# A change to a kernel

A Trainium2 kernel in raw Bass. Each change is traced through the code before it is run; then its result is given, and at the end why.

## The inputs

From the reference program:

~~~python
kernel_name = 'mk_adaln_d1_jaxref_r8_da27e5'
~~~

The reference program's inputs, by name, type and shape:

~~~text
L0_attn_x: float32 [32, 256, 128]
L0_attn_in_proj_w: float32 [256, 128]
L0_attn_in_proj_b: float32 [256]
L0_attn_conv_w: float32 [128, 1, 4]
L0_attn_conv_b: float32 [128]
L0_attn_A_log: float32 [128, 32]
L0_attn_B_w: float32 [32, 128]
L0_attn_B_b: float32 [32]
L0_attn_C_w: float32 [32, 128]
L0_attn_C_b: float32 [32]
L0_attn_dt_w: float32 [128, 128]
L0_attn_dt_b: float32 [128]
L0_attn_out_w: float32 [128, 128]
L0_attn_out_b: float32 [128]
L0_attn_ln_g: float32 [128]
L0_attn_ln_beta: float32 [128]
L0_ffn_Wg: float32 [128, 8]
L0_ffn_Wu: float32 [8, 128, 256]
L0_ffn_Wd: float32 [8, 256, 128]
L0_ffn_W1: float32 [128, 256]
L0_ffn_W2: float32 [256, 128]
L0_c: float32 [32, 128]
L0_wmod: float32 [128, 768]
~~~

## The kernel

This version passes the check below. Parts that the changes do not touch are left out, as marked.

~~~python
from contextlib import ExitStack
import numpy as np
# ... lines 3 to 8 stand in the diff
NB, L, D, N, K = 32, 256, 128, 32, 4
F, E, MOD = 256, 8, 6
P = 128
T = 16
TOK = T * NB
NT = TOK // P
SPT = P // NB
CH = L // T
BQ = P // N
BG = NB // BQ
# ... lines 19 to 24 stand in the diff
GATE_MIN = 0.25
# ... lines 26 to 33 stand in the diff
    (6, "c", "ffn", "down3"),
    (7, "a", "prep", "z"), (7, "c", "ffn", "down4"),
    (8, "a", "prep", "dt"), (8, "b", "prep", "b"), (8, "c", "ffn", "down5"),
    (9, "a", "prep", "c0"),
    (10, "a", "prep", "dtx0"),
# ... lines 39 to 41 left out
STAGES = ("prep", "scan", "post", "ffn")
# ... lines 43 to 52 left out
def work_count(name, c):
    n = 0
    for _, _, stage, use in WORK:
        n += active(stage, c)
        if use == name:
            return work_before(c) + n
    raise KeyError(name)
# ... lines 60 to 66 left out
def adaln_block(nc, x, in_w, in_b, conv_w, conv_b, a_log, b_w, b_b, c_w, c_b, dt_w, dt_b, out_w, out_b,
                ln_g, ln_beta, wg, wu, wd, c_t, wmod, out):
    ctx = ExitStack()
    with ctx:
        def sb(name, shape, dt=F32):
            return ctx.enter_context(nc.sbuf_tensor(name, shape, dt))
        def ps(name, shape):
            return ctx.enter_context(nc.psum_tensor(name, shape, F32))
        def sem(name):
# ... lines 76 to 94 stand in the diff
        g_row = sb("g_row", [P, D])
        beta_row = sb("beta_row", [P, D])
        ident = sb("ident", [P, P])
        shift_a = sb("shift_a", [P, 1, D])
        scale_a = sb("scale_a", [P, 1, D])
        gate_g = sb("gate_g", [P, 1, D])
        gate_beta = sb("gate_beta", [P, 1, D])
# ... lines 102 to 110 stand in the diff
        zero_t = sb("zero_t", [P, 1])
        iota_e = sb("iota_e", [P, 1, E])
        x_in = sb("x_in", [P, NT + 1, D])
        bn1 = sb("bn1", [P, NT + 1, 6])
# ... lines 115 to 141 stand in the diff
        mv2 = sb("mv2", [P, NT, 2])
        ve2 = sb("ve2", [P, NT])
        rstd2 = sb("rstd2", [P, NT])
# ... lines 145 to 152 left out
        lg = sb("lg", [P, NT, E])
        top_v = sb("top_v", [P, NT, 8])
        top_i = sb("top_i", [P, NT, 8], U32)
        top_f = sb("top_f", [P, NT, 2])
        rt = sb("rt", [P, 4, NT])
# ... lines 158 to 170 stand in the diff
        ffn_in = sem("ffn_in")
        ident_set = sem("ident_set")
        diag_set = sem("diag_set")
# ... lines 174 to 176 left out
        set_up = sem("set_up")
        a_exp = sem("a_exp")
        started = sem("started")
        work_full = sem("work_full")
        work_read = sem("work_read")
# ... lines 182 to 185 left out
        xn_done = sem("xn_done")
        h_scaled = sem("h_scaled")
        h_done = sem("h_done")
        h_res_done = sem("h_res_done")
        conv_step = sem("conv_step")
        xs_done = sem("xs_done")
        dt_exp_done = sem("dt_exp_done")
# ... lines 193 to 207 stand in the diff
        rstd2_done = sem("rstd2_done")
        on_done = sem("on_done")
# ... lines 210 to 222 left out
        kept = sem("kept")
        final_step = sem("final_step")
# ... lines 225 to 231 stand in the diff
        x_steps = x.rearrange("b (c j t) d -> c t b j d", c=CH, t=SPT)
        out_steps = out.rearrange("b (c j t) d -> c t b j d", c=CH, t=SPT)
        LOADS = 16 * (SPT + 1)
        MOVES = 16 * SPT
        def rows(t):
            return slice(t * NB, (t + 1) * NB)
# ... lines 238 to 240 left out
        def _(sp):
# ... lines 242 to 253 left out
            def body(c):
# ... lines 255 to 257 left out
                if active("scan", c):
                    if not isinstance(c, int) or c >= 1:
                        sp.wait_ge(x2_step, 3 * c)
                    for t in range(SPT):
                        sp.dma_start(x_res[rows(t), :, :], x_steps[c, t]).then_inc(x_res_loaded, 16)
# ... lines 263 to 283 stand in the diff
            def inverse_root(var, ve, rstd, n, mv_done, ve_done, rstd_done, q, per):
                pool.wait_ge(mv_done, per * (q + 1))
                nc.gpsimd.tensor_tensor(ve[:, :], var, eps_t[:, 0:1].broadcast_to([P, n]), ALU.add).then_inc(ve_done, 1)
# ... lines 287 to 302 stand in the diff
                for k in range(T):
                    if k == 0 and ffn:
                        q = c - 2
                        pool.wait_ge(x2_step, 3 * (q + 1))
                        if later or q >= 1:
                            pool.wait_ge(final_step, 2 * q)
                        nc.gpsimd.tensor_tensor(x2_keep[:, :, :], x2[:, :, :],
                                                zero_t[:, 0:1].unsqueeze(2).broadcast_to([P, NT, D]), ALU.add).then_inc(kept, 1)
                    if k == 1 and prep:
# ... lines 312 to 321 stand in the diff
                                                ALU.add).then_inc(h_done, 1)
                    if k == 2 and post:
# ... lines 324 to 331 stand in the diff
                            nc.gpsimd.tensor_tensor(o[:, :, :], o[:, :, :], gate_g[:, :, :].broadcast_to([P, NT, D]),
                                                    ALU.mult).then_inc(x2_step, 1)
                            pool.wait_ge(x2_step, 3 * q + 1)
                            nc.gpsimd.tensor_tensor(o[:, :, :], o[:, :, :], gate_beta[:, :, :].broadcast_to([P, NT, D]),
                                                    ALU.add).then_inc(x2_step, 1)
# ... lines 337 to 341 left out
                            nc.gpsimd.tensor_tensor(x2[:, :, :], o[:, :, :], x_res[:, :, :], ALU.add).then_inc(x2_step, 1)
                    if k == 4 and prep:
                        q = c + 1
                        pool.wait_ge(work_read, work_count("xc_next", c))
                        if later or q >= 1:
# ... lines 347 to 353 stand in the diff
                            nc.gpsimd.tensor_tensor(dst[:, :], xc[:, tap * NB:tap * NB + TOK],
                                                    conv_w_sb[:, tap:tap + 1].broadcast_to([P, TOK]), ALU.mult)\
# ... lines 356 to 362 stand in the diff
                    if k == 5 and post:
                        q = c - 1
                        inverse_root(mv3[:, :, 1], ve3, rstd3, NT, mv3_done, ve3_done, rstd3_done, q, NT)
                    if k == 6 and prep:
                        q = c + 1
                        if later or q >= 2:
                            pool.wait_ge(work_read, work_count("proj", c))
                        settle()
# ... lines 371 to 378 stand in the diff
                            nc.gpsimd.tensor_tensor(h2[:, :, :], h2[:, :, :], scale_b[:, :, :].broadcast_to([P, NT, D]),
                                                    ALU.mult).then_inc(h2_step, 1)
                            pool.wait_ge(h2_step, 2 * q + 1)
                            nc.gpsimd.tensor_tensor(h2[:, :, :], h2[:, :, :], shift_b[:, :, :].broadcast_to([P, NT, D]),
                                                    ALU.add).then_inc(h2_step, 1)
                    if k == 9 and prep:
                        q = c + 1
                        pool.wait_ge(dt_done, q + 1)
# ... lines 387 to 396 stand in the diff
                            pool.wait_ge(work_read, work_count(f"down{e}", c))
                            if e >= 2:
                                pool.wait_ge(acc_step, E * q + e - 1)
                            nc.gpsimd.tensor_tensor(acc[:, :, :], acc[:, :, :],
                                                    scaled[:, e % 2, :].rearrange("p (j d) -> p j d", j=NT),
                                                    ALU.add).then_inc(acc_step, 1)
# ... lines 403 to 415 stand in the diff
        def _(act):
            for i, (dst, src) in enumerate(params):
                if i % 2 == 1:
                    act.dma_start(dst, src).then_inc(params_in, 16)
# ... lines 420 to 424 left out
            def settle():
                act.wait_ge(started, 1)
            def full(name, c):
                act.wait_ge(work_full, work_count(name, c))
            def decays(half, q, n0, n1):
# ... lines 430 to 433 left out
                for n in range(n0, n1):
                    nc.scalar.activation(decay[:, half * HT:(half + 1) * HT, :, n],
                                         dt[:, half * HT * NB:(half + 1) * HT * NB].rearrange("p (t b) -> p t b", b=NB),
                                         ACT.Exp, scale=neg_a[:, n:n + 1]).then_inc(decay_made[half], 1)
            def gelu(e, q):
                for f in range(FT):
                    act.wait_ge(up_done[f], EX * q + e + 1)
                    if f == 0 and (e >= HBUF or not isinstance(q, int) or q >= 1):
# ... lines 442 to 462 stand in the diff
                            nc.scalar.activation(h_t[:, 0:TOK], work[:, :], ACT.Copy).then_inc(work_read, 1)
                            full("turn_next", c)
                            nc.scalar.activation(h_t[:, TOK:], work[:, 0:NB], ACT.Copy).then_inc(work_read, 1)
                        if scan:
                            decays(1, c, 0, 11)
                    if k == 3:
                        if prep:
# ... lines 470 to 472 left out
                            nc.scalar.activation(xc[:, 2 * NB:2 * NB + TOK], work[:, :], ACT.Identity,
                                                 bias=in_b_sb[:, 0:1]).then_inc(work_read, 1)
                        if scan:
                            decays(1, c, 11, 22)
                    if k == 4 and scan:
                        decays(1, c, 22, N)
                    if k == 7 and prep:
# ... lines 480 to 486 stand in the diff
                        act.wait_ge(conv_step, 2 * K * q + 2 * K - 1)
                        if later or q >= 1:
                            act.wait_ge(work_full, work_count("c1", c))
                            act.wait_ge(dtx_done, q)
                        nc.scalar.activation(xs[:, :], cv[:, :], ACT.Silu, bias=conv_b_sb[:, 0:1]).then_inc(xs_done, 1)
                    if k == 8 and prep:
# ... lines 493 to 510 stand in the diff
                        decays(0, c + 1, 22, N)
                    if k == 15 and post:
                        q = c - 1
                        full("turn2", c)
# ... lines 515 to 520 stand in the diff
            nc.vector.memset(x_in[:, NT, :], 0.0).then_inc(set_up, 1)
            dve.wait_ge(params_in, 16 * len(params))
            nc.vector.tensor_scalar(neg_a[:, :], neg_a[:, :], -5.0, 2.0, ALU.max, ALU.min).then_inc(set_up, 1)
            nc.vector.memset(edge[:, :], 1.0).then_inc(set_up, 1)
            nc.vector.memset(group_mask[:, :], 0.0).then_inc(set_up, 1)
            dve.wait_ge(set_up, 4)
            nc.vector.memset(edge[:, CH - 1:CH], 0.0).then_inc(set_up, 1)
            for i in range(BQ):
                nc.vector.memset(group_mask[i * N:(i + 1) * N, i:i + 1], 1.0).then_inc(set_up, 1)
            nc.vector.memset(eps_t[:, :], EPS).then_inc(set_up, 1)
            nc.vector.memset(minus_half[:, :], -0.5).then_inc(set_up, 1)
# ... lines 532 to 540 stand in the diff
            dve.wait_ge(mod_ready, 1)
            sa, ca, ga, sb_ = (up_ps[0][:, i * D:(i + 1) * D] for i in range(4))
            cb, gb = (up_ps[1][:, i * D:(i + 1) * D] for i in range(2))
            nc.vector.tensor_copy(shift_a[:, 0, :], sa).then_inc(set_up, 1)
# ... lines 545 to 563 left out
            def settle():
                dve.wait_ge(started, 1)
# ... lines 566 to 571 left out
            def normalise(dst, src, mv, rstd, tiles, done):
                for j in range(tiles):
                    nc.vector.tensor_scalar(dst[:, j, :], src[:, j, :], mv[:, j, 0:1], rstd[:, j:j + 1],
                                            ALU.subtract, ALU.mult).then_inc(done, 1)
            def full(name, c):
# ... lines 577 to 601 stand in the diff
                later = not isinstance(c, int)
                for k in range(T):
                    if scan:
                        scan_step(k, c)
                    if k == 0:
                        if scan:
                            full("c1", c)
                            if later or c >= 1:
                                dve.wait_ge(y_done, T * c)
# ... lines 611 to 621 stand in the diff
                            moments(x_in, bn1, mv1, NT + 1, mv1_done)
                    if k == 1:
                        if post:
# ... lines 625 to 629 left out
                            settle()
                            nc.vector.tensor_tensor(o[:, :, :].rearrange("p j d -> p (j d)"), work[:, :],
                                                    h_res[:, q % 2, :], ALU.add).then_inc(work_read, 1)
                        if prep:
# ... lines 634 to 641 stand in the diff
                    if k == 2 and post:
                        q = c - 1
                        dve.wait_ge(rstd2_done, q + 1)
                        normalise(o, o, mv2, rstd2, NT, on_done)
# ... lines 646 to 664 left out
                    if k == 8 and prep:
                        q = c + 1
                        full("dt", c)
                        if later or q >= 1:
# ... lines 669 to 679 stand in the diff
                        if later or q >= 1:
                            dve.wait_ge(decay_made[1], N * q)
                            dve.wait_ge(dtx_done, q)
                        nc.vector.tensor_scalar(dt[:, :], dt_raw[:, :], DT_MIN, DT_MAX, ALU.max, ALU.min).then_inc(dt_done, 1)
# ... lines 684 to 687 left out
                    if ffn:
                        for e in range(EX):
                            if DOWN_AT[e] == k:
                                q = c - 2
# ... lines 692 to 698 stand in the diff
                                    if e >= 3:
                                        dve.wait_ge(acc_step, E * q + e - 2)
# ... lines 701 to 738 left out
        def _(pe):
            pe.wait_ge(cond_ready, 1)
            nc.tensor.matmul(up_ps[0][:, :], cond[:, :], wmod_sb[:, 0:4 * D], start=True, stop=True)
# ... lines 742 to 747 stand in the diff
                    pe.wait_ge(work_read, count)
            def turn_decays(k, q):
                n = T * q + k
                if k % HT == 0:
# ... lines 752 to 754 left out
                for g in range(BG):
                    last = nc.tensor.transpose(decay_ps[:, g, :],
                                               decay[:, k, g * BQ:(g + 1) * BQ, :].rearrange("p b n -> p (b n)"), ident[:, :])
# ... lines 758 to 777 stand in the diff
                pe.wait_ge(state_done, n + 1)
# ... lines 779 to 791 stand in the diff
                    last = nc.tensor.transpose(work[:, i * P:(i + 1) * P], src(j), ident[:, :])
                return last
            def use(name, c):
# ... lines 795 to 803 stand in the diff
                    half = int(name[-1]) * TOK // 2
                    last = nc.tensor.matmul(work[:, 0:TOK // 2], c_w_sb[:, :], xs[:, half:half + TOK // 2], start=True, stop=True)
                elif name == "turn":
                    pe.wait_ge(h_done, c + 2)
                    last = turn(lambda j: h[:, j, :], range(NT))
                elif name == "turn_next":
                    last = turn(lambda j: h[:, j, :], [NT])
                elif name == "xc":
                    last = nc.tensor.matmul(work[:, :], in_w_sb[:, 0:D], h_t[:, 0:TOK], start=True, stop=True)
                elif name == "xc_next":
                    last = nc.tensor.matmul(work[:, 0:NB], in_w_sb[:, 0:D], h_t[:, TOK:], start=True, stop=True)
                elif name == "z":
                    last = nc.tensor.matmul(work[:, :], in_w_sb[:, D:], h_t[:, 0:TOK], start=True, stop=True)
                elif name == "dt":
# ... lines 818 to 828 stand in the diff
                elif name == "turn2":
                    pe.wait_ge(h2_step, 2 * c)
                    last = turn(lambda j: h2[:, j, :], range(NT))
                elif name == "logits":
                    for j in range(NT):
                        last = nc.tensor.matmul(work[:, j * E:(j + 1) * E], h2_t[:, j * P:(j + 1) * P], wg_sb[:, :],
                                                start=True, stop=True)
                else:
# ... lines 837 to 839 left out
                    for j in range(NT):
                        for f in range(FT):
                            last = nc.tensor.matmul(work[:, j * D:(j + 1) * D], hid[:, e % HBUF, f, j * P:(j + 1) * P],
# ... lines 843 to 848 left out
            def up(e, q):
                for f in range(FT):
                    if e >= 1 or not isinstance(q, int) or q >= 1:
                        pe.wait_ge(gelu_done[f], EX * q + e)
                    nc.tensor.matmul(up_ps[f][:, :], wu_sb[:, e, f * P:(f + 1) * P], h2_t[:, :], start=True, stop=True)\
                      .then_inc(up_done[f], 1)
            def body(c):
                prep, scan, post, ffn = (active(s, c) for s in STAGES)
                for k in range(T):
# ... lines 858 to 860 left out
                    elif k == 0 and active("scan", c - 1 if isinstance(c, int) else c):
                        read_out(T - 1, c - 1)
                    if ffn:
                        if k == 0:
                            if isinstance(c, int) and c == 2:
# ... lines 866 to 872 stand in the diff
                        turn_decays(k + 1, c)
                        make_inputs(k + 1, c)
# ... lines 875 to 880 stand in the diff
        "out_b", "ln_g", "ln_beta", "wg", "wu", "wd", "c_t", "wmod"]
def kernel(**inputs):
# ... lines 883 to 885 left out
    def rows_of(v):
        return np.broadcast_to(v, (P, v.shape[0]))
    laid = {
        "x": g["attn_x"],
        "in_w": g["attn_in_proj_w"].T,
        "in_b": g["attn_in_proj_b"].reshape(2, D).T,
# ... lines 892 to 899 stand in the diff
        "dt_b": g["attn_dt_b"].reshape(D, 1),
        "out_w": g["attn_out_w"].T,
        "out_b": rows_of(g["attn_out_b"]),
        "ln_g": rows_of(g["attn_ln_g"]),
# ... lines 904 to 907 left out
        "c_t": np.tile(g["c"].T, (1, SPT)),
# ... lines 909 to 920 left out
~~~

## The check

Each version is built for the chip and then run in the instruction-level simulator with its race detector on. The run must end, and the outputs must be finite and agree with the reference within bounds. A version can fail by a data race, a semaphore race, a deadlock, NaN or inf, wrong values, a read of memory that it has not written, or a refusal by the build. The simulator fills memory that was never written with NaN and refuses most reads of bytes that still belong to an earlier tile. The race detector takes semaphore waits and drains, with what follows from them, as order. Queue order serves between TensorE's matmuls and transposes, except in the row-tile case below; on another engine it does not order a compute instruction's write after an earlier compute instruction's read, whatever the distance. It also counts as data races, when nothing orders them, two engines on one PSUM bank and 32-partition quadrant, reads included; two matmuls from different row tiles of one tiling mode into one bank and quadrant; and two Pool instructions in which different Q7 cores both read or both write the same 16 partitions, the cores being counted from each operand's start partition. A wait on an engine's compute instruction covers its earlier compute instructions. Most reads of SBUF or PSUM bytes last written under another tensor's name are refused, padding included.

## Change 1, to the kernel above

~~~diff
--- before.py
+++ after.py
@@ -3,6 +3,7 @@
 import concourse.bass as bass
 from concourse import mybir
 F32 = mybir.dt.float32
+BF16 = mybir.dt.bfloat16
 U32 = mybir.dt.uint32
 ALU = mybir.AluOpType
 ACT = mybir.ActivationFunctionType
@@ -19,6 +20,8 @@
 HT = T // 2
 FT = F // P
 EX = E + 1
+PARTS = 3
+GV = 4
 HBUF = 3
 CLIP, EPS = 10.0, 1e-5
 DT_MIN, DT_MAX, DT_IN_MAX = 0.001, 0.2, 20.0
@@ -26,8 +29,8 @@
 UP_AT = (0, 0, 1, 5, 5, 6, 10, 10, 11)
 DOWN_AT = (1, 2, 3, 6, 7, 8, 11, 12, 13)
 WORK = [
-    (0, "a", "scan", "dtx1"), (0, "c", "scan", "c1"),
-    (1, "a", "post", "proj"), (1, "c", "ffn", "down0"),
+    (0, "a", "scan", "dtx1"), (0, "b", "scan", "c1"), (0, "c", "post", "turn_y"),
+    (1, "b", "post", "proj"), (1, "c", "ffn", "down0"),
     (2, "a", "prep", "turn"), (2, "b", "prep", "turn_next"), (2, "c", "ffn", "down1"),
     (3, "a", "prep", "xc"), (3, "c", "ffn", "down2"),
     (4, "a", "prep", "xc_next"),
@@ -76,19 +79,18 @@
             return ctx.enter_context(nc.semaphore(name))
         in_w_sb = sb("in_w_sb", [P, 2 * D])
         dt_w_sb = sb("dt_w_sb", [P, D])
-        b_w_sb = sb("b_w_sb", [P, N])
+        b_w_sb = sb("b_w_sb", [P, BQ * N])
         c_w_sb = sb("c_w_sb", [P, BQ * N])
         out_w_sb = sb("out_w_sb", [P, D])
         wg_sb = sb("wg_sb", [P, E])
         wu_sb = sb("wu_sb", [P, EX, F])
         wd_sb = sb("wd_sb", [P, EX, FT, D])
-        wmod_sb = sb("wmod_sb", [P, MOD * D])
         cond = sb("cond", [P, P])
         in_b_sb = sb("in_b_sb", [P, 2])
         conv_w_sb = sb("conv_w_sb", [P, K])
         conv_b_sb = sb("conv_b_sb", [P, 1])
         neg_a = sb("neg_a", [P, N])
-        b_b_row = sb("b_b_row", [P, 1, N])
+        b_b_col = sb("b_b_col", [P, 1])
         c_b_col = sb("c_b_col", [P, 1])
         dt_b_sb = sb("dt_b_sb", [P, 1])
         out_b_row = sb("out_b_row", [P, 1, D])
@@ -102,9 +104,9 @@
         shift_b = sb("shift_b", [P, 1, D])
         scale_b = sb("scale_b", [P, 1, D])
         gate_b = sb("gate_b", [P, 1, D])
-        gate_t = sb("gate_t", [P, 4, D])
-        batch_mask = sb("batch_mask", [P, NB])
+        spread = sb("spread", [PARTS * NB, NB, N], BF16)
         group_mask = sb("group_mask", [P, BQ])
+        ident_b = sb("ident_b", [P, P], BF16)
         edge = sb("edge", [P, CH])
         eps_t = sb("eps_t", [P, 1])
         minus_half = sb("minus_half", [P, 1])
@@ -115,27 +117,26 @@
         mv1 = sb("mv1", [P, NT + 1, 2])
         ve1 = sb("ve1", [P, NT + 1])
         rstd1 = sb("rstd1", [P, NT + 1])
-        xn = sb("xn", [P, NT + 1, D])
         h = sb("h", [P, NT + 1, D])
         h_res = sb("h_res", [P, 2, TOK])
         h_t = sb("h_t", [P, TOK + NB])
         xc = sb("xc", [P, (T + K - 1) * NB])
         cv = sb("cv", [P, TOK])
-        cv_tap = sb("cv_tap", [P, TOK])
         xs = sb("xs", [P, TOK])
         z_act = sb("z_act", [P, 2, TOK])
         dt_raw = sb("dt_raw", [P, TOK])
-        dt_exp = sb("dt_exp", [P, TOK])
         dt = sb("dt", [P, TOK])
         dtx = sb("dtx", [P, TOK])
-        dtx_tok = sb("dtx_tok", [P, NT, D])
-        b_tok = sb("b_tok", [P, NT, N])
-        b_diag = sb("b_diag", [P, 2, NB, N])
-        c_diag = sb("c_diag", [P, TOK])
+        scratch = sb("scratch", [P, TOK])
+        dtx_part = sb("dtx_part", [P, T, PARTS, NB], BF16)
+        dtx_rows = sb("dtx_rows", [PARTS * NB, T, D], BF16)
+        b_q = sb("b_q", [P, 2, T * BG])
+        c_diag = sb("c_diag", [P, T, BG, NB + BQ])
         decay = sb("decay", [P, T, NB, N])
         state = sb("state", [P, 2, BG * D])
+        scaled_in = sb("scaled_in", [P, 2, BG, D])
         prod = sb("prod", [P, BG * D])
-        total = sb("total", [P, BG * D])
+        y_tok = sb("y_tok", [P, NT, D])
         yz = sb("yz", [P, TOK])
         o = sb("o", [P, NT, D])
         bn2 = sb("bn2", [P, NT, 6])
@@ -158,13 +159,14 @@
         pick = sb("pick", [P, 2, NT, E])
         cw = sb("cw", [P, NT, E])
         hid = sb("hid", [P, HBUF, FT, TOK])
+        wmod_sb = hid[:, 0, :, :].rearrange("p f t -> p (f t)")[:, 0:MOD * D]
+        gate_t = hid[:, 1, 0, :].rearrange("p (i d) -> p i d", i=4)
         scaled = sb("scaled", [P, 2, TOK])
         acc = sb("acc", [P, NT, D])
         x2_keep = sb("x2_keep", [P, NT, D])
-        out_sb = sb("out_sb", [P, NT, D])
         decay_ps = ps("decay_ps", [P, BG, D])
         input_ps = ps("input_ps", [P, BG, D])
-        y_ps = ps("y_ps", [P, TOK])
+        y_ps = ps("y_ps", [P, NT, D])
         up_ps = [ps(f"up_ps{f}", [P, TOK]) for f in range(FT)]
         work = ps("work", [P, TOK])
         params_in = sem("params_in")
@@ -193,15 +195,17 @@
         dt_log_done = sem("dt_log_done")
         dt_done = sem("dt_done")
         dtx_done = sem("dtx_done")
-        b_diag_done = sem("b_diag_done")
+        parts_step = sem("parts_step")
         decay_made = [sem("decay_made0"), sem("decay_made1")]
         decay_turned = sem("decay_turned")
         input_made = sem("input_made")
+        scaled_v = sem("scaled_v")
+        scaled_a = sem("scaled_a")
         decayed = sem("decayed")
         added = sem("added")
         state_done = sem("state_done")
         y_done = sem("y_done")
-        yz_done = sem("yz_done")
+        y_kept = sem("y_kept")
         x_res_loaded = sem("x_res_loaded")
         mv2_done = sem("mv2_done")
         ve2_done = sem("ve2_done")
@@ -225,7 +229,7 @@
         stored = sem("stored")
         block = ctx.enter_context(nc.Block())
         params = [(in_w_sb[:, :], in_w), (in_b_sb[:, :], in_b), (conv_w_sb[:, :], conv_w), (conv_b_sb[:, :], conv_b),
-                  (neg_a[:, :], a_log), (b_w_sb[:, :], b_w), (b_b_row[:, 0, :], b_b), (c_w_sb[:, :], c_w),
+                  (neg_a[:, :], a_log), (b_w_sb[:, :], b_w), (b_b_col[:, :], b_b), (c_w_sb[:, :], c_w),
                   (c_b_col[:, :], c_b), (dt_w_sb[:, :], dt_w), (dt_b_sb[:, :], dt_b), (out_w_sb[:, :], out_w),
                   (out_b_row[:, 0, :], out_b), (g_row[:, :], ln_g), (beta_row[:, :], ln_beta), (wg_sb[:, :], wg),
                   (cond[:, :], c_t), (wmod_sb[:, :], wmod)]
@@ -263,21 +267,23 @@
                 if active("ffn", c):
                     sp.wait_ge(final_step, 2 * (c - 1))
                     for t in range(SPT):
-                        sp.dma_start(out_steps[c - 2, t], out_sb[rows(t), :, :]).then_inc(stored, 16)
+                        sp.dma_start(out_steps[c - 2, t], acc[rows(t), :, :]).then_inc(stored, 16)
             macros(sp, body, loop_to=CH - 3)
             sp.wait_ge(stored, MOVES * CH)
         @block.gpsimd
         def _(pool):
             nc.gpsimd.memset(ident[:, :], 0.0).then_inc(ident_set, 1)
-            nc.gpsimd.memset(batch_mask[:, :], 0.0).then_inc(ident_set, 1)
+            nc.gpsimd.memset(spread[:, :, :], 0.0).then_inc(ident_set, 1)
             pool.wait_ge(ident_set, 2)
             nc.gpsimd.affine_select(out=ident[:, :], in_=ident[:, :], compare_op=ALU.not_equal, fill=1.0, base=0,
                                     pattern=[[-1, P]], channel_multiplier=1).then_inc(diag_set, 1)
-            for t in range(SPT):
-                pool.wait_ge(diag_set, t + 1)
-                nc.gpsimd.affine_select(out=batch_mask[:, :], in_=batch_mask[:, :], compare_op=ALU.not_equal, fill=1.0,
-                                        base=-t * NB, pattern=[[-1, NB]], channel_multiplier=1).then_inc(diag_set, 1)
-            pool.wait_ge(diag_set, SPT + 1)
+            pool.wait_ge(diag_set, 1)
+            nc.gpsimd.tensor_copy(ident_b[:, :], ident[:, :]).then_inc(ident_set, 1)
+            for i in range(PARTS):
+                pool.wait_ge(diag_set, i + 1)
+                nc.gpsimd.affine_select(out=spread[:, :, :], in_=spread[:, :, :], compare_op=ALU.not_equal, fill=1.0,
+                                        base=-i * NB, pattern=[[-1, NB], [0, N]], channel_multiplier=1).then_inc(diag_set, 1)
+            pool.wait_ge(diag_set, PARTS + 1)
             pool.wait_ge(started, 1)
             def settle():
                 pool.wait_ge(started, 1)
@@ -287,16 +293,6 @@
                 pool.wait_ge(ve_done, q + 1)
                 nc.gpsimd.tensor_tensor(rstd[:, :], ve[:, :], minus_half[:, 0:1].broadcast_to([P, n]),
                                         ALU.pow).then_inc(rstd_done, 1)
-            def make_b_diag(j, q):
-                if j >= 2:
-                    pool.wait_ge(input_made, T * q + SPT * (j - 1))
-                elif not isinstance(q, int) or q >= 1:
-                    pool.wait_ge(input_made, T * q - SPT * (1 - j))
-                if j == 0:
-                    pool.wait_ge(work_read, work_count("b", q - 1))
-                nc.gpsimd.tensor_tensor(
-                    b_diag[:, j % 2, :, :], b_tok[:, j:j + 1, :].broadcast_to([P, NB, N]),
-                    batch_mask[:, :].unsqueeze(2).broadcast_to([P, NB, N]), ALU.mult).then_inc(b_diag_done, 1)
             def body(c):
                 prep, scan, post, ffn = (active(s, c) for s in STAGES)
                 later = not isinstance(c, int)
@@ -312,10 +308,7 @@
                         q = c + 1
                         inverse_root(mv1[:, :, 1], ve1, rstd1, NT + 1, mv1_done, ve1_done, rstd1_done, q, NT + 1)
                         pool.wait_ge(xn_done, (NT + 1) * (q + 1))
-                        if later or q >= 1:
-                            pool.wait_ge(work_full, work_count("turn_next", c - 1))
-                            pool.wait_ge(h_res_done, q)
-                        nc.gpsimd.tensor_tensor(h[:, :, :], xn[:, :, :], scale_a[:, :, :].broadcast_to([P, NT + 1, D]),
+                        nc.gpsimd.tensor_tensor(h[:, :, :], h[:, :, :], scale_a[:, :, :].broadcast_to([P, NT + 1, D]),
                                                 ALU.mult).then_inc(h_scaled, 1)
                         pool.wait_ge(h_scaled, q + 1)
                         nc.gpsimd.tensor_tensor(h[:, :, :], h[:, :, :], shift_a[:, :, :].broadcast_to([P, NT + 1, D]),
@@ -324,8 +317,6 @@
                         q = c - 1
                         inverse_root(mv2[:, :, 1], ve2, rstd2, NT, mv2_done, ve2_done, rstd2_done, q, NT)
                     if k == 3:
-                        if scan:
-                            make_b_diag(2, c)
                         if post:
                             q = c - 1
                             pool.wait_ge(on_done, NT * (q + 1))
@@ -347,7 +338,7 @@
                             pool.wait_ge(xs_done, q)
                         n = (K + K) * q
                         for tap in range(K):
-                            dst = cv if tap == 0 else cv_tap
+                            dst = cv if tap == 0 else scratch
                             if tap >= 2:
                                 n_ = (n + 2 * tap - 1)
                                 pool.wait_ge(conv_step, n_)
@@ -356,7 +347,7 @@
                               .then_inc(conv_step, 1)
                             if tap >= 1:
                                 pool.wait_ge(conv_step, n + 2 * tap)
-                                nc.gpsimd.tensor_tensor(cv[:, :], cv[:, :], cv_tap[:, :], ALU.add).then_inc(conv_step, 1)
+                                nc.gpsimd.tensor_tensor(cv[:, :], cv[:, :], scratch[:, :], ALU.add).then_inc(conv_step, 1)
                         pool.wait_ge(conv_step, n + 2 * K - 1)
                         nc.gpsimd.tensor_tensor(xc[:, 0:2 * NB], xc[:, TOK:TOK + 2 * NB],
                                                 zero_t[:, 0:1].broadcast_to([P, 2 * NB]), ALU.add).then_inc(conv_step, 1)
@@ -371,8 +362,6 @@
                         nc.gpsimd.tensor_tensor(h_res[:, q % 2, :].rearrange("p (j d) -> p j d", j=NT), h[:, 0:NT, :],
                                                 out_b_row[:, :, :].broadcast_to([P, NT, D]), ALU.add).then_inc(h_res_done, 1)
                     if k == 7:
-                        if scan:
-                            make_b_diag(3, c)
                         if post:
                             q = c - 1
                             pool.wait_ge(n2_done, NT * (q + 1))
@@ -387,10 +376,18 @@
                         if later or q >= 1:
                             pool.wait_ge(work_full, work_count("dtx1", c))
                         nc.gpsimd.tensor_tensor(dtx[:, :], dt[:, :], xs[:, :], ALU.mult).then_inc(dtx_done, 1)
-                    if k == 12 and prep:
-                        make_b_diag(0, c + 1)
-                    if k == 15 and prep:
-                        make_b_diag(1, c + 1)
+                        n = 4 * q
+                        part = [dtx_part[:, :, i, :] for i in range(PARTS)]
+                        whole, rest = (v[:, :].rearrange("p (t b) -> p t b", b=NB) for v in (dtx, scratch))
+                        nought = zero_t[:, 0:1].unsqueeze(2).broadcast_to([P, T, NB])
+                        pool.wait_ge(dtx_done, q + 1)
+                        nc.gpsimd.tensor_tensor(part[0], whole, nought, ALU.add).then_inc(parts_step, 1)
+                        pool.wait_ge(parts_step, n + 1)
+                        nc.gpsimd.tensor_tensor(rest, whole, part[0], ALU.subtract).then_inc(parts_step, 1)
+                        pool.wait_ge(parts_step, n + 2)
+                        nc.gpsimd.tensor_tensor(part[1], rest, nought, ALU.add).then_inc(parts_step, 1)
+                        pool.wait_ge(parts_step, n + 3)
+                        nc.gpsimd.tensor_tensor(part[2], rest, part[1], ALU.subtract).then_inc(parts_step, 1)
                     for e in range(1, EX):
                         if ffn and DOWN_AT[e] == k:
                             q = c - 2
@@ -403,13 +400,11 @@
                     if k == 14 and ffn:
                         q = c - 2
                         pool.wait_ge(acc_step, E * (q + 1))
-                        if later or q >= 1:
-                            pool.wait_ge(stored, MOVES * q)
-                        nc.gpsimd.tensor_tensor(out_sb[:, :, :], acc[:, :, :], gate_b[:, :, :].broadcast_to([P, NT, D]),
+                        nc.gpsimd.tensor_tensor(acc[:, :, :], acc[:, :, :], gate_b[:, :, :].broadcast_to([P, NT, D]),
                                                 ALU.mult).then_inc(final_step, 1)
                         pool.wait_ge(final_step, 2 * q + 1)
                         pool.wait_ge(kept, q + 1)
-                        nc.gpsimd.tensor_tensor(out_sb[:, :, :], out_sb[:, :, :], x2_keep[:, :, :],
+                        nc.gpsimd.tensor_tensor(acc[:, :, :], acc[:, :, :], x2_keep[:, :, :],
                                                 ALU.add).then_inc(final_step, 1)
             macros(pool, body)
         @block.scalar
@@ -442,21 +437,38 @@
                         old = (e - HBUF, q) if e >= HBUF else (e - HBUF + EX, q - 1)
                         act.wait_ge(work_full, work_count(f"down{old[0]}", old[1] + 2))
                     nc.scalar.activation(hid[:, e % HBUF, f, :], up_ps[f][:, :], ACT.Gelu).then_inc(gelu_done[f], 1)
+            def dtx_half(half):
+                nc.scalar.activation(dtx_rows[:, half * HT:(half + 1) * HT, :].rearrange("p t d -> p (t d)"),
+                                     work[0:PARTS * NB, :].bitcast(BF16), ACT.Copy).then_inc(work_read, 1)
+            def scale_inputs(k, q):
+                n = T * q + k
+                act.wait_ge(input_made, n + 1)
+                if not isinstance(q, int) or n >= 2:
+                    act.wait_ge(added, n - 1)
+                settle()
+                for g in range(GV, BG):
+                    last = nc.scalar.activation(scaled_in[:, k % 2, g, :], input_ps[:, g, :], ACT.Copy,
+                                                scale=b_q[:, q % 2, k * BG + g:k * BG + g + 1])
+                last.then_inc(scaled_a, 1)
             def body(c):
                 prep, scan, post, ffn = (active(s, c) for s in STAGES)
                 later = not isinstance(c, int)
                 for k in range(T):
+                    if k == 0 and scan:
+                        full("dtx1", c)
+                        if later or c >= 1:
+                            act.wait_ge(input_made, T * c)
+                        dtx_half(1)
+                    if k == 0 and post:
+                        q = c - 1
+                        act.wait_ge(y_done, T * (q + 1))
+                        if later or q >= 1:
+                            act.wait_ge(work_full, work_count("turn_y", c - 1))
+                        nc.scalar.activation(y_tok[:, :, :], y_ps[:, :, :], ACT.Copy).then_inc(y_kept, 1)
                     if ffn:
                         for e in range(EX):
                             if UP_AT[e] == k:
                                 gelu(e, c - 2)
-                    if k == 0 and scan:
-                        full("dtx1", c)
-                        if later or c >= 1:
-                            act.wait_ge(input_made, T * c)
-                        nc.scalar.activation(dtx_tok[:, NT // 2:NT, :],
-                                             work[:, 0:TOK // 2].rearrange("p (j d) -> p j d", d=D),
-                                             ACT.Copy).then_inc(work_read, 1)
                     if k == 2:
                         if prep:
                             full("turn", c)
@@ -480,7 +492,7 @@
                         q = c + 1
                         full("z", c)
                         if later or q >= 2:
-                            act.wait_ge(yz_done, q - 1)
+                            act.wait_ge(work_read, work_count("turn_y", c))
                         settle()
                         nc.scalar.activation(z_act[:, q % 2, :], work[:, :], ACT.Silu,
                                              bias=in_b_sb[:, 1:2]).then_inc(work_read, 1)
@@ -493,18 +505,24 @@
                         q = c + 1
                         act.preload_act_table_set("natural_log_exp_and_others")
                         act.wait_ge(work_read, work_count("dt", c))
-                        nc.scalar.activation(dt_exp[:, :], dt_raw[:, :], ACT.Exp).then_inc(dt_exp_done, 1)
+                        nc.scalar.activation(dt_raw[:, :], dt_raw[:, :], ACT.Exp).then_inc(dt_exp_done, 1)
                         act.wait_ge(dt_exp_done, q + 1)
-                        nc.scalar.activation(dt_raw[:, :], dt_exp[:, :], ACT.Ln, bias=1.0).then_inc(dt_log_done, 1)
+                        nc.scalar.activation(dt_raw[:, :], dt_raw[:, :], ACT.Ln, bias=1.0).then_inc(dt_log_done, 1)
+                        full("b", c)
+                        settle()
+                        for i in range(BQ):
+                            last = nc.scalar.activation(
+                                b_q[i * N:(i + 1) * N, q % 2, :],
+                                work[i * N:(i + 1) * N, :].rearrange("p (g b) -> p g b", b=BQ)[:, :, i],
+                                ACT.Identity, bias=b_b_col[i * N:(i + 1) * N, 0:1])
+                        last.then_inc(work_read, 1)
                     if k == 9 and prep:
                         decays(0, c + 1, 0, 11)
                     if k == 10 and prep:
                         full("dtx0", c)
                         if later or c >= 0:
                             act.wait_ge(input_made, T * c + HT)
-                        nc.scalar.activation(dtx_tok[:, 0:NT // 2, :],
-                                             work[:, 0:TOK // 2].rearrange("p (j d) -> p j d", d=D),
-                                             ACT.Copy).then_inc(work_read, 1)
+                        dtx_half(0)
                     if k == 12 and prep:
                         decays(0, c + 1, 11, 22)
                     if k == 13 and prep:
@@ -515,6 +533,10 @@
                         nc.scalar.activation(h2_t[:, :], work[:, :], ACT.Copy).then_inc(work_read, 1)
                         act.wait_ge(gap_done, q + 1)
                         nc.scalar.activation(rt[:, 1, :], rt[:, 0, :], ACT.Exp).then_inc(gap_exp, 1)
+                    if k < T - 1 and scan:
+                        scale_inputs(k + 1, c)
+                    elif k == T - 1 and prep:
+                        scale_inputs(0, c + 1)
             macros(act, body)
         @block.vector
         def _(dve):
@@ -532,9 +554,10 @@
             nc.vector.memset(zero_t[:, :], 0.0).then_inc(set_up, 1)
             nc.vector.memset(xc[:, 0:2 * NB], 0.0).then_inc(set_up, 1)
             nc.vector.memset(state[:, 1, :], 0.0).then_inc(set_up, 1)
+            nc.vector.memset(c_diag[:, :, :, :], 0.0).then_inc(set_up, 1)
             for e in range(E):
                 nc.vector.memset(iota_e[:, 0, e:e + 1], float(e)).then_inc(set_up, 1)
-            n = 4 + 1 + BQ + 5 + E
+            n = 4 + 1 + BQ + 6 + E
             dve.wait_ge(a_exp, 1)
             nc.vector.tensor_scalar(neg_a[:, :], neg_a[:, :], -1.0, None, ALU.mult).then_inc(set_up, 1)
             n += 1
@@ -577,25 +600,30 @@
                 dve.wait_ge(work_full, work_count(name, c))
             def c_diagonal(half):
                 nc.vector.scalar_tensor_tensor(
-                    out=c_diag[:, half * TOK // 2:(half + 1) * TOK // 2].rearrange("p (g b) -> p g b", b=BQ),
+                    out=c_diag[:, half * HT:(half + 1) * HT, :, 0:BQ].rearrange("p t g b -> p (t g) b"),
                     in0=work[:, 0:TOK // 2].rearrange("p (g b) -> p g b", b=BQ), scalar=c_b_col[:, 0:1],
                     in1=group_mask[:, :].unsqueeze(1).broadcast_to([P, HT * BG, BQ]),
                     op0=ALU.add, op1=ALU.mult).then_inc(work_read, 1)
             def scan_step(k, c):
                 n = T * c + k
+                dve.wait_ge(input_made, n + 1)
+                nc.vector.tensor_tensor(scaled_in[:, k % 2, 0:GV, :], input_ps[:, 0:GV, :],
+                                        b_q[:, c % 2, k * BG:k * BG + GV].unsqueeze(2).broadcast_to([P, GV, D]),
+                                        ALU.mult).then_inc(scaled_v, 1)
                 dve.wait_ge(decay_turned, n + 1)
                 if not isinstance(c, int) or n >= 1:
                     dve.wait_ge(state_done, n)
                 nc.vector.tensor_tensor(prod[:, :], decay_ps[:, :, :].rearrange("p g d -> p (g d)"),
                                         state[:, (k + 1) % 2, :], ALU.mult).then_inc(decayed, 1)
-                dve.wait_ge(input_made, n + 1)
+                dve.wait_ge(scaled_v, n + 1)
+                dve.wait_ge(scaled_a, n + 1)
                 dve.wait_ge(decayed, n + 1)
-                nc.vector.tensor_tensor(total[:, :], input_ps[:, :, :].rearrange("p g d -> p (g d)"), prod[:, :],
+                nc.vector.tensor_tensor(prod[:, :], scaled_in[:, k % 2, :, :].rearrange("p g d -> p (g d)"), prod[:, :],
                                         ALU.add).then_inc(added, 1)
                 dve.wait_ge(added, n + 1)
                 if not isinstance(c, int) or n >= 2:
                     dve.wait_ge(y_done, n - 1)
-                nc.vector.tensor_scalar(state[:, k % 2, :], total[:, :], -CLIP, CLIP, ALU.max,
+                nc.vector.tensor_scalar(state[:, k % 2, :], prod[:, :], -CLIP, CLIP, ALU.max,
                                         ALU.min).then_inc(state_done, 1)
             def body(c):
                 prep, scan, post, ffn = (active(s, c) for s in STAGES)
@@ -611,11 +639,9 @@
                             c_diagonal(1)
                         if post:
                             q = c - 1
-                            dve.wait_ge(y_done, T * (q + 1))
-                            if later or q >= 1:
-                                dve.wait_ge(work_full, work_count("proj", c - 1))
+                            full("turn_y", c)
                             settle()
-                            nc.vector.tensor_tensor(yz[:, :], y_ps[:, :], z_act[:, q % 2, :], ALU.mult).then_inc(yz_done, 1)
+                            nc.vector.tensor_tensor(yz[:, :], work[:, :], z_act[:, q % 2, :], ALU.mult).then_inc(work_read, 1)
                         if prep:
                             q = c + 1
                             dve.wait_ge(x_loaded, LOADS * (q + 1))
@@ -634,8 +660,9 @@
                             q = c + 1
                             dve.wait_ge(rstd1_done, q + 1)
                             if later or q >= 1:
-                                dve.wait_ge(h_scaled, q)
-                            normalise(xn, x_in, mv1, rstd1, NT + 1, xn_done)
+                                dve.wait_ge(work_full, work_count("turn_next", c - 1))
+                                dve.wait_ge(h_res_done, q)
+                            normalise(h, x_in, mv1, rstd1, NT + 1, xn_done)
                         if post:
                             dve.wait_ge(work_read, work_count("proj", c))
                             moments(o, bn2, mv2, NT, mv2_done)
@@ -669,11 +696,6 @@
                             dve.wait_ge(dt_done, q)
                         nc.vector.tensor_scalar(dt_raw[:, :], work[:, :], dt_b_sb[:, 0:1], DT_IN_MAX, ALU.add,
                                                 ALU.min).then_inc(work_read, 1)
-                        full("b", c)
-                        if later or q >= 1:
-                            dve.wait_ge(b_diag_done, NT * q)
-                        nc.vector.tensor_tensor(b_tok[:, :, :], work[:, 0:NT * N].rearrange("p (j n) -> p j n", n=N),
-                                                b_b_row[:, :, :].broadcast_to([P, NT, N]), ALU.add).then_inc(work_read, 1)
                     if k == 9 and prep:
                         q = c + 1
                         dve.wait_ge(dt_log_done, q + 1)
@@ -692,7 +714,7 @@
                                 full(f"down{e}", c)
                                 if e == 0:
                                     if later or q >= 1:
-                                        dve.wait_ge(final_step, 2 * q)
+                                        dve.wait_ge(stored, MOVES * q)
                                     nc.vector.tensor_copy(acc[:, :, :], work[:, :].rearrange("p (j d) -> p j d", d=D))\
                                       .then_inc(work_read, 1)
                                 else:
@@ -742,6 +764,7 @@
             nc.tensor.matmul(up_ps[1][:, 0:2 * D], cond[:, :], wmod_sb[:, 4 * D:], start=True, stop=True).then_inc(mod_ready, 1)
             pe.wait_ge(started, 1)
             pe.wait_ge(diag_set, 1)
+            pe.wait_ge(ident_set, 3)
             def free_work(name, c):
                 count = work_count(name, c) - 1
                 if not isinstance(c, int) or count >= 1:
@@ -758,20 +781,17 @@
                 last.then_inc(decay_turned, 1)
             def make_inputs(k, q):
                 n = T * q + k
-                j, t = k // SPT, k % SPT
-                if t == 0:
-                    pe.wait_ge(b_diag_done, NT * q + j + 1)
                 if k == 0:
                     pe.wait_ge(work_read, work_count("dtx0", q - 1))
                 if k == HT:
                     pe.wait_ge(work_read, work_count("dtx1", q))
                 if not isinstance(q, int) or n >= 1:
-                    pe.wait_ge(added, n)
+                    pe.wait_ge(scaled_v, n)
+                    pe.wait_ge(scaled_a, n)
                 for g in range(BG):
-                    last = nc.tensor.matmul(
-                        input_ps[:, g, :],
-                        b_diag[rows(t), j % 2, g * BQ:(g + 1) * BQ, :].rearrange("p b n -> p (b n)"),
-                        dtx_tok[rows(t), j, :], start=True, stop=True)
+                    last = nc.tensor.matmul(input_ps[:, g, :],
+                                            spread[:, g * BQ:(g + 1) * BQ, :].rearrange("p b n -> p (b n)"),
+                                            dtx_rows[:, k, :], start=True, stop=True)
                 last.then_inc(input_made, 1)
             def read_out(k, q):
                 n = T * q + k
@@ -779,13 +799,13 @@
                 if k == 0:
                     pe.wait_ge(work_read, work_count("c0", q - 1))
                     if not isinstance(q, int) or q >= 1:
-                        pe.wait_ge(yz_done, q)
+                        pe.wait_ge(y_kept, q)
                 if k == HT:
                     pe.wait_ge(work_read, work_count("c1", q))
+                blocks = c_diag[:, k, :, :].rearrange("p g b -> p (g b)")
                 for g in range(BG):
-                    col = k * NB + g * BQ
-                    last = nc.tensor.matmul(y_ps[:, col:col + BQ], state[:, k % 2, g * D:(g + 1) * D],
-                                            c_diag[:, col:col + BQ], start=True, stop=True)
+                    last = nc.tensor.matmul(y_ps[rows(k % SPT), k // SPT, :], blocks[:, g * NB:(g + 1) * NB],
+                                            state[:, k % 2, g * D:(g + 1) * D], start=(g == 0), stop=(g == BG - 1))
                 last.then_inc(y_done, 1)
             def turn(src, tiles):
                 for i, j in enumerate(tiles):
@@ -795,9 +815,12 @@
                 free_work(name, c)
                 if name in ("dtx0", "dtx1"):
                     q = c + 1 if name == "dtx0" else c
-                    pe.wait_ge(dtx_done, q + 1)
-                    half = int(name[-1]) * NT // 2
-                    last = turn(lambda j: dtx[:, j * P:(j + 1) * P], range(half, half + NT // 2))
+                    pe.wait_ge(parts_step, 4 * (q + 1))
+                    pe.wait_ge(diag_set, PARTS + 1)
+                    for t in range(HT):
+                        last = nc.tensor.transpose(
+                            work[0:PARTS * NB, :].bitcast(BF16)[:, t * D:(t + 1) * D],
+                            dtx_part[:, int(name[-1]) * HT + t, :, :].rearrange("p i b -> p (i b)"), ident_b[:, :])
                 elif name in ("c0", "c1"):
                     q = c + 1 if name == "c0" else c
                     pe.wait_ge(xs_done, q + 1)
@@ -818,11 +841,11 @@
                     pe.wait_ge(xs_done, c + 2)
                     last = nc.tensor.matmul(work[:, :], dt_w_sb[:, :], xs[:, :], start=True, stop=True)
                 elif name == "b":
-                    for j in range(NT):
-                        last = nc.tensor.matmul(work[:, j * N:(j + 1) * N], xs[:, j * P:(j + 1) * P], b_w_sb[:, :],
-                                                start=True, stop=True)
+                    last = nc.tensor.matmul(work[:, :], b_w_sb[:, :], xs[:, :], start=True, stop=True)
+                elif name == "turn_y":
+                    pe.wait_ge(y_kept, c)
+                    last = turn(lambda j: y_tok[:, j, :], range(NT))
                 elif name == "proj":
-                    pe.wait_ge(yz_done, c)
                     for j in range(NT):
                         last = nc.tensor.matmul(work[:, j * D:(j + 1) * D], yz[:, j * P:(j + 1) * P], out_w_sb[:, :],
                                                 start=True, stop=True)
@@ -866,7 +889,7 @@
                                 pe.wait_ge(ffn_in, 32)
                             pe.wait_ge(work_read, work_count("turn2", c - 1))
                         for e in range(EX):
-                            if UP_AT[e] == k:
+                            if UP_AT[e] == k and (e == 0 or UP_AT[e - 1] != k):
                                 up(e, c - 2)
                     uses(k, "b", c)
                     if k < T - 1 and scan:
@@ -875,6 +898,10 @@
                     elif k == T - 1 and prep:
                         turn_decays(0, c + 1)
                         make_inputs(0, c + 1)
+                    if ffn:
+                        for e in range(1, EX):
+                            if UP_AT[e] == k and UP_AT[e - 1] == k:
+                                up(e, c - 2)
                     uses(k, "c", c)
             macros(pe, body)
 _INS = ["x", "in_w", "in_b", "conv_w", "conv_b", "a_log", "b_w", "b_b", "c_w", "c_b", "dt_w", "dt_b", "out_w",
@@ -892,8 +919,8 @@
         "conv_w": g["attn_conv_w"].reshape(D, K),
         "conv_b": g["attn_conv_b"].reshape(D, 1),
         "a_log": g["attn_A_log"],
-        "b_w": g["attn_B_w"].T,
-        "b_b": rows_of(g["attn_B_b"]),
+        "b_w": np.tile(g["attn_B_w"].T, (1, BQ)),
+        "b_b": np.tile(g["attn_B_b"], BQ).reshape(P, 1),
         "c_w": np.tile(g["attn_C_w"].T, (1, BQ)),
         "c_b": np.tile(g["attn_C_b"], BQ).reshape(P, 1),
         "dt_w": g["attn_dt_w"].T,
~~~

### Trace

1. Inventory, in diff order.
- Constants: BF16, PARTS=3, GV=4. WORK: c1 moves to 0b, turn_y (post) is new at 0c, proj moves to 1b.
- Buffers: wmod_sb and gate_t become views of hid. b_b_row, batch_mask, xn, cv_tap, dt_exp, dtx_tok, b_tok, b_diag, total and out_sb go. b_b_col, spread, ident_b, scratch, dtx_part, dtx_rows, b_q, scaled_in and y_tok come. b_w_sb and c_diag widen and y_ps is reshaped.
- Semaphores: parts_step, scaled_v, scaled_a and y_kept replace b_diag_done and yz_done.
- Pool: builds spread, works in place on h and acc, splits dtx.
- ScalarE: dtx halves, y_tok, b_q, in-place exp, half of the input scaling.
- VectorE: the other half, in-place prod, yz from work.
- TensorE: spread matmuls, accumulating read_out, bf16 transposes, second up of a pair moved later.
- Host: b_w and b_b tiled.

2. Does SBUF still fit? c_diag is 16·8·36·4=18432 B, decay 65536, scaled_in 8192, hid 12288. Bytes per partition in declaration order reach 22216 after the weights and columns, 30276 after iota_e, 33036 after rstd1, 60684 after scratch, 87308 after c_diag, 152844 after decay, 179468 after o, 179628 after rstd2. Lines 145-152 are left out; their uses name x_res, x2, h2, h2_t and four small ones, about 8352. lg through cw bring 188844, hid 201132, and scaled, acc and x2_keep 209324. The Trainium skill's SBUF page gives about 208 KiB, 212992, so some 3.6 KB remain. PSUM is 2+2+1+2+1=8 banks.

3. Pool set-up. ident_set takes 1 and 2 from the memsets and 3 from the ident_b copy, issued after `diag_set` 1. Spread selects wait for diag_set 1, 2, 3 and raise it to 4; the value p-32i-b is zero exactly at row 32i+b. PE waits for diag_set 1 and ident_set 3, and for 4 before dtx0. VectorE's `4 + 1 + BQ + 6 + E` counts eps, minus_half, zero, xc, state and c_diag: six. The count agrees.

4. Views of hid: 2·512=1024 columns hold 768 for wmod; hid[:,1,0,:] holds 4·128. Set-up finishes before `started`; the first gelu comes in body 2 on data downstream of it. The name stays hid, so no foreign-name read.

5. dtx split. For q=0: dtx_done 1, then parts_step 1,2,3,4, each dependence waited for. Could scratch collide with convolution taps? Tap 1 writes scratch in the next body after `work_read` of xc_next; PE got there only after dtx0, which waited for 4(q+1). Conversely conv_step 2K-1 is waited for before the split. Could dtx_part be rewritten under PE? `work_full` of dtx1 precedes the dtx multiply. Closed.

6. bf16 transposes: input [128,96], output [96,128] at column t·128 of a 1024-wide bf16 view, even and 4-byte aligned, so the skill's PSUM page on 2-byte transposes puts each element at its own address. ScalarE reads exactly 96×1024. dtx_half(0) waits for input_made 16c+8, dtx_half(1) for 16c: the matmul readers of each half.

7. Input matmul: K=96, bf16 both sides, output partition (b,n), summing three parts. b matmul gives [(i n), token]; token/4=8t+g, remainder i, so `b_q[...,k * BG + g]` holds batch 4g+i on partitions 32i+n. It matches the state layout. b_q's increment precedes dtx0's, and make_inputs(0) waits for dtx0; both scalers wait for input_made. The old b_q slot was read by steps whose scaled_v and scaled_a PE has already waited for.

8. Scaling. Groups 0..3 are bytes 0..2047 of input_ps, one bank; 4..7 the next. VectorE and ScalarE therefore touch different banks. PE rewrites after both semaphores reach n. scaled_in slot k%2: ScalarE waits for added n-1, which covers step n-2; VectorE waited for added inside step n-1. prod: decayed, added and state_done each stand between write and next access.

9. read_out. Window g is flat columns 32g..32g+31; block g sits at 36g..36g+3, window position 4g..4g+3. For g=0 that is 0..3, for g=3 12..15, for g=7 252..255 in 224..255. Block g+1 starts at 36g+36, outside; block g-1 ends before 32g for g≤8. Padding was zeroed by memset. Output rows 32(k%4), bank column k//4. Does `start=(g == 0)` damage earlier steps? It clears bits, not data, over that bank and quadrant, per the skill's PSUM page, and no other group is open. Column tiles differ, row tile is the same.

10. y path: ScalarE waits for y_done 16c and for turn_y of c-1, then y_kept. read_out(0,c) waits for y_kept c. turn_y waits for y_kept c; yz is written after full turn_y, whose PE order puts proj of c-1 before it. free_work(proj) waits for the read of turn_y, covering yz. z_act slot: q=2 in body 1 waits for turn_y of body 1, reader of chunk 0. Right.

11. h in place: VectorE waits for turn_next c-1 and h_res_done q before writing; Pool waits for xn_done. dt_raw in place: Exp then dt_exp_done then Ln; VectorE's next write follows dt_done. acc: VectorE's e=0 copy waits for stored MOVES·q; store q itself cannot be in flight, because it needs final_step 2(q+1). So the shared DMA count is exact.

12. Deadlock at k=0: PE does dtx1, read_out(15), up(0), c1, turn_decays(1), make_inputs(1), up(1), turn_y. ScalarE does dtx_half(1), y_tok, gelu(0), gelu(1), scale_inputs(1). c1 needs dtx_half(1), which precedes the gelus. make_inputs(1) needs scaled_a 16c+1, given at the end of the previous body. up(1) needs gelu(0). No cycle. At k=10, dtx0 is issued, then up(6), make_inputs(11), up(7); gelu(7) precedes dtx_half(0), and only a later free_work needs it. At k=5 the pair 3,4 needs down0 and down1, already issued. At k=8 ScalarE waits for b, which needs VectorE's dt read after step 8, whose scaled_a came at k=7. First trip: at c=-1, k=15, scale_inputs(0,0) needs n≥2 for no wait. Body c = CH: post without scan still runs the elif read_out.

13. Operand legality: ScalarE Copy with a per-partition scale and PSUM input is sound; VectorE has one PSUM input; Pool touches no PSUM. The macros lines that make `q % 2` are left out, and the new scale column depends on them; nothing printed shows a refusal.

14. Forecast: no fault was found. The riskiest new access is the input_ps hand-off split between two engines, closed by `pe.wait_ge(scaled_v, n)` and `pe.wait_ge(scaled_a, n)`. What remains is builder acceptance of the new bitcast and scalar forms. The version should pass.

Verdict before the run: it passes the check (chance of passing: 80 in 100).

### Result

The version passed the check.

## Why change 1 passed

A near version failed with a data race:

~~~text
PsumBankConflict: PSUM bank conflict (core 0): Activation READ(input_ps) and the earlier DVE READ(input_ps) both use PSUM bank 3, partitions 0-31, and nothing orders them: the earlier instruction is DVE instruction #60 and engine Activation is only synchronized with DVE instructions through #59.
Prior Instruction I-2421 : DVE TensorTensor wait:S[input_made]>=1 out=[dt.float32@scaled_in_set:[[2048, 128], [1, 768]]] in=[dt.float32@input_ps_set:[[1024, 128], [1, 768]], dt.float32@b_q_set:[[256, 128], [1, 6], [0, 128]]] op=AluOpType.mult  update:S[scaled_v]++1
[cut]
~~~

From that version to this one:

~~~diff
--- before.py
+++ after.py
@@ -22,5 +22,5 @@
 EX = E + 1
 PARTS = 3
-GV = 6
+GV = 4
 HBUF = 3
 CLIP, EPS = 10.0, 1e-5
~~~

The place that could most easily break is `input_ps`, which the change gives to two readers that nothing orders. Before these reads, the only wait on work of the same step is the one for `input_made`, on both engines; ScalarE's wait for `added` at n - 1 covers step n - 2. ScalarE never waits for `scaled_v` of the same step, and VectorE reads `input_ps` before it waits for `scaled_a`.

The check counts two engines on one PSUM bank and 32-partition quadrant as a race, reads included. The Trainium skill's PSUM page reports the same collision as measured on trn2 for a ScalarE read against a VectorE read. With nothing to order the two reads, only different banks make this pair safe.

A group is 128 fp32, or 512 bytes, so a 2 KiB bank holds four groups. With `GV = 4`, VectorE reads groups 0..3, bytes 0..2047. `for g in range(GV, BG)` gives ScalarE groups 4..7, bytes 2048..4095. The split falls on the bank edge.

With `GV = 6`, VectorE's slice runs to byte 3071, and its groups 4 and 5 share the second bank with ScalarE's 6 and 7. The near version's message shows this: DVE instruction #60 reads `[1, 768]`, six groups, after `S[input_made]>=1`. The conflict is on bank 3, and ScalarE is synchronized with DVE only through #59. `GV` is the only line that differs. The waits on `scaled_v` and `scaled_a` hold back TensorE's next write, and they do not order the two reads.

The trace in hindsight. The forecast was right. Step 8 decided it: groups 0..3 fill one bank, 4..7 the next, so the two engines "touch different banks".

Step 12 is false in "only a later free_work needs it". The read of dtx0 is also awaited by `make_inputs` at k == 0, through `pe.wait_ge(work_read, work_count("dtx0", q - 1))`. That comes at k = 15, so the order still holds. The same step's "needs n≥2 for no wait" has the condition backwards: `scale_inputs` waits for `added` from n = 2 on, and n = 0 skips the wait.

Step 14 names the waits on `scaled_v` and `scaled_a` as closing the hand-off. They close only TensorE's rewrite; the bank split of step 8 keeps the two readers apart.

Step 2 guessed 8352 bytes for left-out lines, and steps 12 and 13 leaned on unprinted lines. The pass settles, for the build and the simulator, the space and the acceptance of the bitcast, the scalar forms and `q % 2`.

To carry over. When a change splits one PSUM tensor between VectorE and ScalarE with no wait between them, compute the split point in bytes and check that it falls on a 2 KiB bank edge. Reads against reads count, and disjoint columns of one bank do not help.
